# A change to a kernel

A Trainium2 kernel in raw Bass. Each change is traced through the code before it is run; then its result is given, and at the end why.

## The inputs

The reference program's inputs, by name, type and shape:

~~~text
L0_attn_hidden_states: float32 [4, 256, 512]
L0_attn_Wq: float32 [4096, 512]
L0_attn_Wk: float32 [1024, 512]
L0_attn_Wv: float32 [1024, 512]
L0_attn_Wo: float32 [512, 4096]
L0_attn_Wg: float32 [4096, 512]
L0_attn_Win: float32 [32, 512]
L0_attn_dt_bias: float32 [32]
L0_attn_A_log_bias: float32 [32]
L0_attn_gnorm_w: float32 [128]
L0_ffn_router_weight: float32 [64, 512]
L0_ffn_router_bias: float32 [64]
L0_ffn_expert_bias: float32 [64, 512]
L1_attn_in_proj_w: float32 [18560, 512]
L1_attn_conv_w: float32 [10240, 1, 4]
L1_attn_conv_b: float32 [10240]
L1_attn_dt_bias: float32 [128]
L1_attn_A_log: float32 [128]
L1_attn_D: float32 [128]
L1_attn_norm_w: float32 [8192]
L1_attn_out_proj_w: float32 [512, 8192]
L1_ffn_A: float32 [64, 16, 512]
L1_ffn_B: float32 [64, 512, 16]
L1_ffn_Wr: float32 [64, 512]
~~~

## The kernel

This version passes the check below. Parts that the changes do not touch are left out, as marked.

~~~python
from contextlib import ExitStack
import numpy as np
import concourse.bass as bass
from concourse import mybir
F32, F32R, BF16 = mybir.dt.float32, mybir.dt.float32r, mybir.dt.bfloat16
ALU = mybir.AluOpType
ACT = mybir.ActivationFunctionType
AX = mybir.AxisListType
ds = bass.ds
P = 128
NB, SEQ, HID = 4, 256, 512
TOK = NB * SEQ
NT = TOK // P
KC = HID // P
SLAB = 512
HALF = TOK // 2
EPS = 1e-5
HEAD = 32
# ... lines 19 to 21 left out
INTER = H1 * P1
# ... lines 23 to 34 left out
def alone(eng):
    eng.nop(nofuse=True)
# ... lines 37 to 44 left out
def build(nc, d, out):
    K = Core()
    with ExitStack() as ctx:
        K.sems = []
        def sem(name):
# ... lines 50 to 52 left out
        def sb(name, shape, dt=F32):
            return ctx.enter_context(nc.sbuf_tensor(name, shape, dt))
        K.X = sb("X", [P, NT, HID])
        K.XTH = sb("XTH", [P, KC, TOK], F32R)
        K.XTL = sb("XTL", [P, KC, TOK], F32R)
        K.SH = [sb(f"slab_hi{i}", [P, KC, SLAB], F32R) for i in range(2)]
        K.SL = [sb(f"slab_lo{i}", [P, KC, SLAB], F32R) for i in range(2)]
        K.RAW = [sb(f"slab_raw{i}", [P, SLAB]) for i in range(KC)]
        K.ident = sb("ident", [P, P])
        K.st6 = sb("stats", [P, NT, 6])
        K.mv = sb("mean_var", [P, NT, 2])
        K.rstd = sb("rstd", [P, NT])
        K.mhalf = sb("minus_half", [P, NT])
        def bank(name):
            return ctx.enter_context(nc.psum_tensor(name, [P, SLAB], F32))
        K.PJ = [bank("proj0"), bank("proj1")]
        K.PT = bank("turned")
        K.PD = bank("decay")
        K.PY = bank("core_y")
        K.PO = bank("core_o")
        K.raw_loaded = [sem(f"raw_loaded{c}") for c in range(KC)]
        K.hi_done, K.lo_done = sem("hi_done"), sem("lo_done")
        K.unit_done = sem("unit_done")
        K.y_ready, K.turned = sem("y_ready"), sem("turned")
        K.ot_hi, K.ot_lo = sem("ot_hi"), sem("ot_lo")
        K.slab = K.unit = K.tile = 0
        S = {n: sem(n) for n in SEMS}
        K.S = S
# ... lines 81 to 114 left out
def load_chunk(K, sp, n, c, src, width=SLAB):
    sp.wait_ge(K.lo_done, HEAD + KC * n + c - (KC - 1))
    sp.dma_start(K.RAW[c][:, 0:width], src).then_inc(K.raw_loaded[c], 16)
def split_hi(nc, K, act, n, par, c, last_unit, width=SLAB, scale=1.0):
# ... lines 119 to 125 left out
def split_lo(nc, K, dve, n, par, c, width=SLAB, scale=None):
# ... lines 127 to 134 left out
def unit(nc, K, pe, par, parts, wait_slab=None, wait_tile=None):
# ... lines 136 to 160 left out
def turn_tile(nc, K, pe, m, src, free, count, bank=None):
    bank = K.PT if bank is None else bank
    pe.wait_ge(K.y_ready, HEAD + m + 1)
    pe.wait_ge(free, HEAD + count)
# ... lines 165 to 167 left out
def tile_hi(nc, K, act, m, t, out_unit, bank=None):
# ... lines 169 to 172 left out
def tile_lo(nc, K, dve, m, t, bank=None):
# ... lines 174 to 177 left out
def setup_phase(nc, K, d):
    S = K.S
    rest = [s for s in K.sems if s is not S["loaded"] and s is not S["loaded2"]]
    with nc.Block() as block:
        @block.sync
        def _(sp):
            sp.sem_inc(S["loaded"], HEAD)
            sp.sem_inc(S["loaded2"], HEAD)
            for i, sem in enumerate((S["loaded"], S["loaded2"])):
                sp.dma_start(K.X[:, i * NT // 2:(i + 1) * NT // 2, :],
                             d["x"][i * HALF:(i + 1) * HALF, :].rearrange("(t p) n -> p t n", p=P)).then_inc(sem, 16)
# ... lines 189 to 210 left out
def first_lo(nc, K, dve, n, width):
    for c in range(KC):
        split_lo(nc, K, dve, n, n % 2, c, width=width)
def stream_stats(nc, K, t, sem):
    nc.vector.bn_stats(K.st6[:, t, :], K.X[:, t, :]).then_inc(sem, 1)
def tile_aggr(nc, K, dve, v, t):
    dve.wait_ge(K.S[f"stats_{v}"], HEAD + t + 1)
    nc.vector.bn_aggr(K.mv[:, t, :], K.st6[:, t, :]).then_inc(K.S[f"aggr_{v}"], 1)
RSTD_OF = [(0, 4), (4, 5), (5, 6), (6, 7), (7, 8)]
def tiles_rstd(nc, K, pool, v, k, ve):
# ... lines 221 to 223 left out
    nc.gpsimd.tensor_scalar(ve[:, a:b], K.mv[:, a:b, 1], EPS, None, ALU.add).then_inc(K.S[f"rs_{v}"], 1)
    pool.wait_ge(K.S[f"rs_{v}"], HEAD + 2 * k + 1)
    alone(pool)
    nc.gpsimd.tensor_tensor(K.rstd[:, a:b], ve[:, a:b], K.mhalf[:, a:b], ALU.pow).then_inc(K.S[f"rs_{v}"], 1)
# ... lines 228 to 242 left out
def tile_xt_lo(nc, K, dve, v, t, bank):
    dve.wait_ge(K.S[f"xh_{v}"], HEAD + t + 1)
    cols = slice(t * P, (t + 1) * P)
    nc.vector.tensor_tensor(K.XTL[:, :, cols], bank[:, :].rearrange("p (c n) -> p c n", c=KC),
                            K.XTH[:, :, cols].bitcast(F32), ALU.subtract).then_inc(K.S[f"xl_{v}"], 1)
def head_phase(nc, K, d, sums, dtk, upto, left):
    S = K.S
    stats, aggr, rs, xn, xnT, xh, xl = (S[f"{n}_a"] for n in ("stats", "aggr", "rs", "xn", "xnT", "xh", "xl"))
    ld, av, vv, tt, cc, st = (S[f"{n}_0"] for n in ("dt_ld", "dt_a", "dt_v", "dt_T", "dt_c", "dt_st"))
    N = K.slab
    Q4 = NT // 2
    def sb(name, shape, dt=F32):
        return K.mem.enter_context(nc.sbuf_tensor(f"hd_{name}", shape, dt))
    ve = sb("var_eps", [P, NT])
# ... lines 257 to 260 left out
    ones = sb("ones", [P, P])
# ... lines 262 to 271 left out
    def _(sp):
        first_loads(K, sp, N, d["w_dt0"], P)
        sp.dma_start(bias[:, :], d["dt_bias0"]).then_inc(ld, 16)
        sp.dma_start(alog[:, :], d["a_log0"]).then_inc(ld, 16)
# ... lines 276 to 296 left out
    K.store_sums, K.decay_turns, K.decay_copies, K.dt_unit = store_sums, decay_turns, decay_copies, dt_unit
# ... lines 298 to 312 left out
    def _(pool):
        for half in range(2):
# ... lines 315 to 317 left out
            nc.gpsimd.tensor_scalar(ve[:, a], K.mv[:, a, 1], EPS, None, ALU.add).then_inc(rs, 1)
            pool.wait_ge(rs, HEAD + 2 * half + 1)
            alone(pool)
            nc.gpsimd.tensor_tensor(K.rstd[:, a], ve[:, a], K.mhalf[:, a], ALU.pow).then_inc(rs, 1)
    @block.scalar
    def _(act):
# ... lines 324 to 331 left out
        act.wait_ge(ld, HEAD + 32)
        nc.scalar.activation(ea[:, :], alog[:, :], ACT.Exp).then_inc(av, 1)
# ... lines 334 to 339 left out
        for b in range(NB):
            act.wait_ge(K.unit_done, HEAD + (1, 1, 3, 3)[b])
            at = slice(b * H0, (b + 1) * H0)
            nc.scalar.activation(z[at, :], DTB[b // 2][at, (b % 2) * SEQ:(b % 2 + 1) * SEQ], ACT.Identity,
                                 bias=bias[at, :]).then_inc(av, 1)
        act.wait_ge(vv, HEAD + 1)
        nc.scalar.activation(e[:, :], dd[:, :], ACT.Exp).then_inc(av, 1)
        act.wait_ge(vv, HEAD + 2)
        nc.scalar.activation(dd[:, :], w[:, :], ACT.Ln).then_inc(av, 1)
        act.wait_ge(av, HEAD + LN)
        nc.scalar.activation(R[:, :], dd[:, :], ACT.Exp, scale=-1.0).then_inc(av, 1)
    @block.vector
    def _(dve):
        def made(t):
            dve.wait_ge(rs, HEAD + 2 * (t // Q4) + 2)
# ... lines 355 to 368 left out
        for half, (sem, count) in enumerate((("loaded", 16), ("loaded2", 32))):
            dve.wait_ge(S[sem], HEAD + count)
# ... lines 371 to 390 left out
        dve.wait_ge(av, HEAD + Z)
        step(nc.vector.scalar_tensor_tensor(dd[:, :], z[:, :], -1.0, z[:, :], ALU.mult, ALU.min))
        dve.wait_ge(av, HEAD + Z + 1)
# ... lines 394 to 396 left out
        dve.wait_ge(av, HEAD + LN + 1)
# ... lines 398 to 401 left out
        dve.wait_ge(av, HEAD + 1)
# ... lines 403 to 413 left out
def attention_phase(nc, K, d, sums, dtk, upto, left):
    S = K.S
# ... lines 416 to 427 left out
    with ExitStack() as mem:
        def sb(name, shape, dt=F32):
            return mem.enter_context(nc.sbuf_tensor(f"at_{name}", shape, dt))
        TB = [K.PT, K.PD]
        XN_AT = {OFF + 12: (0, 1), OFF + 13: (2, 3)}
        XT_AT = {OFF + 14: (0, 1), OFF + 15: (2, 3)}
        PS = [K.PO, mem.enter_context(nc.psum_tensor("at_scores", [P, SLAB], F32))]
        KV_FIRST = [PS[1], K.PJ[1], mem.enter_context(nc.psum_tensor("at_first_v", [P, SLAB], F32)), K.PY]
        def bank(g, s):
            return KV_FIRST[s] if g == 0 and s < 4 else K.PJ[s % 2]
# ... lines 438 to 443 left out
        ve = sb("var_eps", [P, NT])
        K.XTB = [PS[0], PS[1], PS[0], PS[1]]
# ... lines 446 to 454 left out
        K.OTH = [sb(f"oth{i}", [P, KC, P], F32R) for i in range(2)]
        K.OTL = [sb(f"otl{i}", [P, KC, P], F32R) for i in range(2)]
# ... lines 457 to 507 left out
        def _(pe):
            def pair(g, k):
# ... lines 510 to 513 left out
                js, qs = slice(jt * P, (jt + 1) * P), slice(it * P, (it + 1) * P)
# ... lines 515 to 532 left out
            def round_(g, last):
                n, m = N + 4 * g, T + NT * g
                for s, (kind, i) in enumerate(units):
                    if last:
                        for t in XT_AT.get(s, ()):
                            if t < 2:
                                pe.wait_ge(S["at_m"], HEAD + PAIRS * KV0)
                            tile_xt_turn(nc, K, pe, "b", t, XN[t], K.XTB[t], max(t - 1, 0))
# ... lines 541 to 548 left out
                    if r in TURN:
                        t = TURN.index(r)
                        free, count = (K.ot_lo, m + t - 1) if t >= 2 else (S["at_v"], 2 * g + t + 1)
                        turn_tile(nc, K, pe, m + t, GT[t % GRING], free, count, TB[t % 2])
# ... lines 553 to 600 left out
        def _(act):
# ... lines 602 to 607 left out
            def round_(g, last):
                n, u, m = N + 4 * g, U + SLOTS * g, T + NT * g
                for s, (kind, i) in enumerate(units):
# ... lines 611 to 651 left out
                    if last:
                        for t in XT_AT.get(s, ()):
                            tile_xt_hi(nc, K, act, "b", t, K.XTB[t])
# ... lines 655 to 659 left out
                    elif kind == "g":
                        act.wait_ge(K.unit_done, HEAD + u + s + 1)
                        act.wait_ge(K.turned, HEAD + m + before(i) + 1)
                        nc.scalar.activation(GT[i % GRING][:, :], K.PJ[s % 2][:, :], ACT.Tanh, scale=0.5).then_inc(S["at_th"], 1)
# ... lines 664 to 670 left out
        def _(dve):
            dve.wait_ge(S["at_ld"], HEAD + 48)
            def round_(g, last):
                n, u, m = N + 4 * g, U + SLOTS * g, T + NT * g
                for s, (kind, i) in enumerate(units):
# ... lines 676 to 682 left out
                    if r in YSLOT:
# ... lines 684 to 689 left out
                        nc.vector.tensor_reduce(ss[t % 2][:, :], SQ[t % 2][:, :].rearrange("p (h n) -> p h n", h=REP0),
                                                AX.X, ALU.add).then_inc(S["at_ss"], 1)
# ... lines 692 to 699 left out
                    if last:
                        for t in XT_AT.get(s, ()):
                            tile_xt_lo(nc, K, dve, "b", t, K.XTB[t])
# ... lines 703 to 714 left out
                    elif kind == "g":
                        dve.wait_ge(S["at_th"], HEAD + NT * g + i + 1)
                        nc.vector.scalar_tensor_tensor(GT[i % GRING][:, :], GT[i % GRING][:, :], 1.0, K.PJ[s % 2][:, :],
                                                       ALU.add, ALU.mult).then_inc(S["at_gate"], 1)
                    elif kind == "o":
                        dve.wait_ge(K.unit_done, HEAD + u + s + 1)
                        nc.vector.tensor_tensor(K.X[:, i, :], K.PJ[s % 2][:, :], K.X[:, i, :], ALU.add).then_inc(S["at_x"], 1)
                        if last:
                            dve.wait_ge(S["at_x"], HEAD + NT * g + i + 1)
                            stream_stats(nc, K, i, S["stats_b"])
                            tile_aggr(nc, K, dve, "b", i)
                    if last:
                        for t in XN_AT.get(s, ()):
                            if t == 0:
                                dve.wait_ge(S["at_rope"], HEAD + 10 * KV0)
                                dve.wait_ge(S["rs_b"], HEAD + 2)
                            nc.vector.tensor_scalar(XN[t][:, :], K.X[:, t, :], K.mv[:, t, 0:1], K.rstd[:, t:t + 1],
                                                    ALU.subtract, ALU.mult).then_inc(S["xn_b"], 1)
# ... lines 733 to 735 left out
        def _(pool):
# ... lines 737 to 742 left out
            def round_(g, last):
                m = T + NT * g
                for s, (kind, i) in enumerate(units):
                    r = s - OFF
                    if g == 0 and r in (-1, 2, 5, 8):
# ... lines 748 to 753 stand in the diff
                        alone(pool)
                        nc.gpsimd.tensor_scalar(rinv[t % 2][:, :], ss[t % 2][:, :], 4.0 / D0, 4 * EPS, ALU.mult, ALU.add).then_inc(S["at_p"], 1)
                        pool.wait_ge(S["at_p"], HEAD + 2 * (NT * g + t) + 1)
                        alone(pool)
                        nc.gpsimd.tensor_tensor(rinv[t % 2][:, :], rinv[t % 2][:, :], K.mhalf[:, 0:REP0], ALU.pow).then_inc(S["at_p"], 1)
# ... lines 759 to 779 left out
                    if kind == "k" or kind == "q":
# ... lines 781 to 783 left out
                        nc.gpsimd.tensor_tensor(ropeA[q % 3][:, :], ropeA[q % 3][:, :], ropeB[q % 2][:, :], ALU.add).then_inc(S["at_sum"], 1)
# ... lines 785 to 795 left out
def adapter_router(nc, K, d, block, mem, gates, room, XN, XTB, XT_PREV, room_read, room_reads):
    S = K.S
    av, vv, tt, xs = (S[f"{n}_1"] for n in ("rt_a", "rt_v", "rt_T", "rt_x"))
# ... lines 799 to 802 left out
    se, rs, ws = (room[:, 7, (16 + i) * NT:(17 + i) * NT] for i in range(3))
    banks = [K.PT, K.PO]
# ... lines 805 to 808 left out
    def _(pe):
# ... lines 810 to 812 left out
        for t in range(4, NT):
            tile_xt_turn(nc, K, pe, "d", t, XN[t % 4], XTB[t], XT_PREV[t])
# ... lines 815 to 817 left out
        for i in range(2):
            pe.wait_ge(av, HEAD + i + 1)
# ... lines 820 to 823 left out
    def _(act):
        def scores(half):
            act.wait_ge(K.unit_done, HEAD + U + half + 1)
            nc.scalar.activation(scT[:, half * HALF:(half + 1) * HALF], K.PJ[half][:, :], ACT.Copy).then_inc(av, 1)
        tile_xt_hi(nc, K, act, "d", 4, XTB[4])
        act.wait_ge(room_read, HEAD + room_reads)
        scores(0)
        for t in (5, 6, 7):
            tile_xt_hi(nc, K, act, "d", t, XTB[t])
        first_hi(nc, K, act, N + 1, U, SLAB)
        scores(1)
        for i in range(2):
            act.wait_ge(tt, HEAD + i + 1)
            nc.scalar.activation(LG[:, 4 * i:4 * i + 4, :], banks[i][:, :].rearrange("p (t e) -> p t e", t=4)[:, :, 0:NE],
                                 ACT.Copy).then_inc(av, 1)
        act.wait_ge(vv, HEAD + 2)
        nc.scalar.activation(E, LG, ACT.Exp).then_inc(av, 1)
    @block.vector
    def _(dve):
# ... lines 843 to 848 left out
        tile_xt_lo(nc, K, dve, "d", 4, XTB[4])
        for t in (6, 7):
            tile_xn(nc, K, dve, "d", t, XN[t % 4])
        for t in (5, 6, 7):
            tile_xt_lo(nc, K, dve, "d", t, XTB[t])
        first_lo(nc, K, dve, N + 1, SLAB)
        dve.wait_ge(av, HEAD + 4)
# ... lines 856 to 869 left out
        dve.wait_ge(av, HEAD + 5)
        step(nc.vector.scalar_tensor_tensor(R1.rearrange("p t e -> p (t e)"), R2.rearrange("p t e -> p (t e)"),
                                            NEG, E.rearrange("p t e -> p (t e)"), ALU.is_equal, ALU.mult))
        step(nc.vector.tensor_reduce(se[:, :], R1, AX.X, ALU.add))
        step(nc.vector.tensor_scalar(ws[:, :], se[:, :], 0.5, None, ALU.mult))
        step(nc.vector.reciprocal(rs[:, :], ws[:, :]))
        step(nc.vector.tensor_tensor(gates, R1, bc(rs[:, :], [P, NT, NE]), ALU.mult))
# ... lines 877 to 880 left out
def conv_taps(nc, dve, acc, bankp, taps, tap, count):
    a = acc[:, :].rearrange("p (b n) -> p b n", b=2)
    x = bankp[:, :].rearrange("p (b n) -> p b n", b=2)
    for k in range(1, 4):
        if k > 1:
            dve.wait_ge(tap, HEAD + count + k - 1)
        nc.vector.scalar_tensor_tensor(a[:, :, k:], x[:, :, 0:SEQ - k], taps[3 - k], a[:, :, k:],
                                       ALU.mult, ALU.add).then_inc(tap, 1)
# ... lines 889 to 892 left out
def middle_phase(nc, K, d, sums, dtk, signed, from_start, to_end, scratch):
    S = K.S
    R, U = K.slab, K.unit
    DTS, BC = R + 1, R + 2
# ... lines 897 to 900 left out
    def sb(name, shape, dt=F32):
        return mem.enter_context(nc.sbuf_tensor(f"md_{name}", shape, dt))
    XNB, XNC = ([sb(f"xn{i}_{v}", [P, HID]) for i in range(4)] for v in "bc")
    ve = sb("var_eps", [P, NT])
    rbias, EB, scT = sb("router_bias", [P, 1]), sb("expert_bias", [P, HID]), sb("scores_T", [P, TOK])
    LG, E, R1, R2 = (sb(n, [P, NT, NE]) for n in ("scores", "exp", "rest", "rest2"))
    top = sb("top", [P, NT, 8])
    se, rs, ws = sb("sum", [P, NT]), sb("rsum", [P, NT]), sb("wsum", [P, NT])
    wT = sb("wT", [P, SLAB])
    wr, shift, gain = (sb(n, [P, NT]) for n in ("wr", "shift", "gain"))
    z, e, w, dd, q, G, RR = (sb(f"dt{n}", [P, TOK]) for n in ("z", "e", "w", "d", "q", "G", "R"))
    ones = sb("ones", [P, P])
    bias, alog, ea = sb("bias", [P, 1]), sb("alog", [P, 1]), sb("ea", [P, 1])
    acc = [sb(f"acc{i}", [P, HALF]) for i in range(4)]
    E0, E1 = (mem.enter_context(nc.psum_tensor(f"md_bank{i}", [P, SLAB], F32)) for i in range(2))
    block = K.block
    rld, rav, rvv, rtt, rxs, rgn = (S[f"{n}_0"] for n in ("rt_ld", "rt_a", "rt_v", "rt_T", "rt_x", "rt_g"))
# ... lines 918 to 925 stand in the diff
    RING = [K.PJ[1], E0, E1, K.PY, K.PO, K.PJ[0]]
    STEPS = 9
    DT_READY, G_READY, R_READY = 8, 10, 11
    first_block = INTER // P
    SCAN_AT, Q_AT, G_AT, R_AT, STORE_AT = 14, 18, 24, 28, 15
    ROWS_AT = 20
# ... lines 932 to 938 stand in the diff
        sp.dma_start(K.CB[:, :], d["conv_b"]).then_inc(S["bc_ld"], 16)
        sp.wait_ge(S["xnT_b"], HEAD + 4)
        for i in range(2):
            sp.dma_start(EB[i * NE:(i + 1) * NE, :], d["expert_bias"]).then_inc(rld, 16)
# ... lines 943 to 967 left out
    @block.tensor
    def _(pe):
        def turn_b(t):
            tile_xt_turn(nc, K, pe, "b", t, XNB[t % 4], XTB[t], XTB_PREV[t])
# ... lines 972 to 978 stand in the diff
        def weights_turn(h):
            pe.wait_ge(rvv, HEAD + STEPS * h + 8)
            for i in range(2):
                t = 4 * h + 2 * i
                tr = nc.tensor.transpose(RTB[h][:, i * P:(i + 1) * P], R2[:, t:t + 2, :].rearrange("p t e -> p (t e)"), K.ident[:, :])
# ... lines 984 to 990 stand in the diff
                if h:
                    pe.wait_ge(rxs, HEAD + t - 3)
                rows = slice((t % 2) * NE, (t % 2 + 1) * NE)
                nc.tensor.matmul(MIX[t % 4][:, :], wT[rows, (t // 2) * P:(t // 2 + 1) * P], EB[rows, :],
                                 start=True, stop=True).then_inc(rtt, 1)
        def dt_unit(h):
            pe.wait_ge(S["xl_c"], HEAD + 4 * h + 4)
            if h:
                pe.wait_ge(av, HEAD + 2)
            unit(nc, K, pe, K.PJ[0], channel_parts(K, DTS % 2, 0, h), wait_slab=DTS)
# ... lines 1001 to 1004 left out
            tr.then_inc(tt, 1)
        pe.wait_ge(S["at_x"], HEAD + NT * KV0 - 1)
        pe.wait_ge(S["xl_b"], HEAD + 4)
# ... lines 1008 to 1015 stand in the diff
        weights_turn(0)
        mix(0)
        scores_turn(1)
        pe.wait_ge(rav, HEAD + 10)
        for t in range(4):
            turn_c(t)
        dt_unit(0)
        weights_turn(1)
        mix(1)
# ... lines 1025 to 1030 stand in the diff
                dt_unit(1)
            if u == Q_AT:
                turn(q, DT_READY, K.PT, range(4))
                turn(q, DT_READY, K.PD, range(4, NT))
            if u == G_AT:
                pe.wait_ge(cc, HEAD + 2)
                turn(G, G_READY, K.PT, range(4))
                turn(G, G_READY, K.PD, range(4, NT))
            if u == R_AT:
                pe.wait_ge(cc, HEAD + 3)
                turn(RR, R_READY, K.PT, range(0, NT, 2))
            if u == 0:
                pe.wait_ge(rav, HEAD + 12)
            elif u in (3, 4):
                pe.wait_ge(rxs, HEAD + NT)
            elif u == 5:
                pe.wait_ge(av, HEAD + 3)
            elif u >= 6:
                pe.wait_ge(S["bc_tap"], HEAD + 3 * (u - 5))
# ... lines 1050 to 1086 stand in the diff
                alone(pool)
                nc.gpsimd.tensor_tensor(K.SL[n % 2][:, c, :], K.RAW[c][:, :], K.SH[n % 2][:, c, :].bitcast(F32),
                                        ALU.subtract).then_inc(K.lo_done, 1)
        lows(BC + 1)
        pool.wait_ge(av, HEAD + 4)
        alone(pool)
        nc.gpsimd.tensor_scalar(w[:, :], e[:, :], 1.0, None, ALU.add).then_inc(vv, 1)
        pool.wait_ge(vv, HEAD + 2)
        alone(pool)
        nc.gpsimd.tensor_scalar(q[:, :], w[:, :], -1.0, None, ALU.add).then_inc(vv, 1)
# ... lines 1097 to 1101 left out
        pool.wait_ge(av, HEAD + 6)
# ... lines 1103 to 1106 left out
        nc.gpsimd.tensor_tensor(dd[:, :], dd[:, :], G[:, :], ALU.add).then_inc(vv, 1)
        for n in range(BC + 3, BC + 5):
            lows(n)
    def decay_ends(act):
        act.wait_ge(tt, HEAD + 5)
        nc.scalar.activation(to_end[:, :, :].rearrange("p b h -> p (b h)"), K.PT[:, :], ACT.Exp, scale=-1.0).then_inc(cc, 1)
# ... lines 1113 to 1116 left out
    K.decay_ends = decay_ends
    @block.scalar
    def _(act):
        def hi_b(t):
            tile_xt_hi(nc, K, act, "b", t, XTB[t])
        def hi_c(t):
            tile_xt_hi(nc, K, act, "c", t, XTC[t])
        def scores(h):
            act.wait_ge(K.unit_done, HEAD + U + h + 1)
            nc.scalar.activation(scT[:, h * HALF:(h + 1) * HALF], K.PJ[h][:, :], ACT.Identity, bias=rbias[:, :]).then_inc(rav, 1)
        def logits(h):
            act.wait_ge(rtt, HEAD + (1, 7)[h])
            nc.scalar.activation(LG[:, 4 * h:4 * h + 4, :], SCB[h][:, :].rearrange("p (t e) -> p t e", t=4)[:, :, 0:NE],
                                 ACT.Copy).then_inc(rav, 1)
        def expo(h):
            act.wait_ge(rvv, HEAD + STEPS * h + 2)
            nc.scalar.activation(E[:, 4 * h:4 * h + 4, :], LG[:, 4 * h:4 * h + 4, :], ACT.Exp).then_inc(rav, 1)
# ... lines 1134 to 1142 stand in the diff
            act.wait_ge(K.unit_done, HEAD + u_dt[h])
# ... lines 1144 to 1162 stand in the diff
        expo(1)
# ... lines 1164 to 1177 stand in the diff
                    split_hi(nc, K, act, BC + 1, (BC + 1) % 2, c, u_dt[1])
            elif u < 32 and k and c < KC:
                split_hi(nc, K, act, BC + k + 1, (BC + k + 1) % 2, c, u_bc(8 * k - 1))
            if u < 32:
                act.wait_ge(K.unit_done, HEAD + u_bc(u))
# ... lines 1183 to 1188 stand in the diff
            if u == 7:
                act.wait_ge(vv, HEAD + 1)
                nc.scalar.activation(e[:, :], dd[:, :], ACT.Exp).then_inc(av, 1)
            if u == 10:
                act.wait_ge(vv, HEAD + 2)
                nc.scalar.activation(dd[:, :], w[:, :], ACT.Ln).then_inc(av, 1)
                act.wait_ge(av, HEAD + 5)
                nc.scalar.activation(RR[:, :], dd[:, :], ACT.Exp, scale=-1.0).then_inc(av, 1)
            if u == Q_AT:
                for i, bank in enumerate((K.PT, K.PD)):
                    act.wait_ge(tt, HEAD + i + 1)
                    nc.scalar.activation(dtk[:, 4 * i:4 * i + 4, :], bank[:, :].rearrange("p (t h) -> p t h", t=4), ACT.Copy).then_inc(cc, 1)
            if u == G_AT:
                for i, bank in enumerate((K.PT, K.PD)):
                    src = bank[:, :].rearrange("p (t h) -> p t h", t=4)
                    act.wait_ge(tt, HEAD + 2 + i + 1)
                    nc.scalar.activation(signed[:, 4 * i:4 * i + 4, :], src, ACT.Copy, scale=2.0 * i - 1.0).then_inc(cc, 1)
# ... lines 1206 to 1212 stand in the diff
        def lo_c(t):
            tile_xt_lo(nc, K, dve, "c", t, XTC[t])
        done = 0
        def choose(h, i):
            nonlocal done
            a = slice(4 * h, 4 * h + 4)
            tiles = range(4 * h, 4 * h + 4)
            dve.wait_ge(rvv, HEAD + done)
            if i == 1:
                dve.wait_ge(rav, HEAD + (2, 10)[h])
                for t in tiles:
# ... lines 1224 to 1226 left out
            elif i == 3:
                dve.wait_ge(rav, HEAD + (3, 11)[h])
                for t in tiles:
                    op = nc.vector.max(top[:, t, :], E[:, t, :])
            elif i == 4:
                op = nc.vector.tensor_reduce(se[:, a], E[:, a, :], AX.X, ALU.add)
            elif i == 5:
                for t in tiles:
                    op = nc.vector.match_replace(R1[:, t, :], top[:, t, :], E[:, t, :], 0.0)
            elif i == 6:
                op = nc.vector.reciprocal(rs[:, a], se[:, a])
            elif i == 7:
                op = nc.vector.tensor_tensor(R1[:, a, :], E[:, a, :], R1[:, a, :], ALU.subtract)
            elif i == 8:
                op = nc.vector.tensor_tensor(R2[:, a, :], R1[:, a, :], bc(rs[:, a], [P, 4, NE]), ALU.mult)
            else:
# ... lines 1243 to 1248 stand in the diff
                dve.wait_ge(rxs, HEAD + t + 1)
# ... lines 1250 to 1262 stand in the diff
            blk = first_block + 4 * k + u % 4
            dve.wait_ge(S["bc_a"], HEAD + u + 1)
            conv_taps(nc, dve, acc[u % 4], RING[u % 6], [K.CW[:, blk:blk + 1, i] for i in range(3)], S["bc_tap"], 3 * u)
        made = 0
        def step(op):
            nonlocal made
            made += 1
# ... lines 1270 to 1311 stand in the diff
                dve.wait_ge(av, HEAD + 3)
                step(nc.vector.scalar_tensor_tensor(dd[:, :], z[:, :], -1.0, z[:, :], ALU.mult, ALU.min))
            if u == SCAN_AT - 1:
                made += 5
                after_last()
                step(nc.vector.scalar_tensor_tensor(q[:, :], z[:, :], 0.0, dd[:, :], ALU.max, ALU.add))
# ... lines 1318 to 1321 left out
            if u in (SCAN_AT, SCAN_AT + 1):
                after_last()
                for t in range(4 * (u - SCAN_AT), 4 * (u - SCAN_AT) + 4):
                    scan = nc.vector.tensor_tensor_scan(G[:, t * P:(t + 1) * P], ones[:, :], z[:, t * P:(t + 1) * P],
                                                        0.0, ALU.mult, ALU.add)
# ... lines 1327 to 1336 left out
def mixer_phase(nc, K, d, sums, scratch, dtk, signed, from_start, to_end, out):
    S = K.S
# ... lines 1339 to 1355 left out
    gain = 1.0 / (INTER // G1)
# ... lines 1357 to 1359 left out
    with ExitStack() as mem:
        def sb(name, shape, dt=F32):
            return mem.enter_context(nc.sbuf_tensor(f"mx_{name}", shape, dt))
        PX = mem.enter_context(nc.psum_tensor("mx_normed", [P, SLAB], F32))
        PD = [K.PD, mem.enter_context(nc.psum_tensor("mx_decay1", [P, SLAB], F32))]
        TB = [K.PT, PX]
        def turned_in(last, s, t):
            return K.PT if last and s == 1 and t == 7 else TB[t % 2]
        XTB = [PX, PD[0], PD[1], PX, PD[0], PD[1], PX, PD[0]]
        XB_FIRST = [PD[1], K.PJ[0], K.PJ[1], K.PY, PD[1], K.PJ[0], K.PJ[1], K.PY]
        XB_LATER = [K.PJ[0], PD[1], K.PJ[1], K.PY, PD[1], K.PJ[0], K.PJ[1], K.PY]
# ... lines 1371 to 1388 left out
        K.OTH = [sb(f"oth{i}", [P, KC, P], F32R) for i in range(2)]
        K.OTL = [sb(f"otl{i}", [P, KC, P], F32R) for i in range(2)]
        GB, tri, DB, NW = K.GB, K.tri, K.DB, K.NW
        SSQ, ms, R1 = sb("ssq", [P, 2, NT]), sb("ms", [P, NT]), sb("r1", [P, NT])
        ve = sb("var_eps", [P, NT])
# ... lines 1394 to 1427 left out
        def _(pe):
            def product(q, s, t):
# ... lines 1430 to 1435 left out
                for h in range(HH1):
                    for e in range(COLS):
                        part = slice(e * P // COLS, (e + 1) * P // COLS)
# ... lines 1439 to 1441 left out
                if t % 2:
# ... lines 1443 to 1446 left out
                    nc.tensor.matmul(K.PO[:, :], CBL[:, b, :], XDH[b % 2][:, :, :], start=True, stop=False)
                    nc.tensor.matmul(K.PO[:, :], CBH[:, b, :], XDL[:, :, :], start=False, stop=False)
                    nc.tensor.matmul(K.PO[:, :], CBH[:, b, :], XDH[b % 2][:, :, :], start=False, stop=True).then_inc(S["mx_pof"], 1)
            def half(g, s, last):
                q = 2 * g + s
                n, m = N + 3 * q, T + NT * q
                for sl, (kind, i) in enumerate(units):
                    r = sl - OFF
                    if last and s == 1:
                        for t in XT_AT.get(sl, ()):
                            tile_xt_turn(nc, K, pe, "d", t, XN[t % 4], XTB[t], XT_PREV[t])
                    if r in TURN:
                        t = TURN.index(r)
                        free, count = (K.ot_lo, m + t - 1) if t >= 2 else (S["mx_hs"], NT * q + 8)
                        if last and s == 1 and t == 7:
                            count = m + 7
                        turn_tile(nc, K, pe, m + t, GT[t % GRING], free, count, turned_in(last, s, t))
# ... lines 1464 to 1475 left out
                    if s == 0 and sl in (4, 6):
# ... lines 1477 to 1481 left out
                        for k in range(4):
                            tk = slice((4 * i4 + k) * P, (4 * i4 + k + 1) * P)
                            mm = nc.tensor.matmul(K.PO[:, k * P:(k + 1) * P], BT[:, tk], CT[:, tk], start=True, stop=True)
                        mm.then_inc(S["mx_a"], 1)
                    if s == 0 and sl == 8:
                        pe.wait_ge(S["mx_cb"], HEAD + 2 * g + 2)
                        for b in range(NB):
                            mm = nc.tensor.matmul(K.PO[:, b * P:(b + 1) * P], BT[:, 2 * b * P:(2 * b + 1) * P],
# ... lines 1490 to 1524 left out
        def _(act):
            act.wait_ge(S["dt_st_1"], HEAD + 16)
            act.wait_ge(S["mx_ld"], HEAD + 48)
            def half(g, s, last):
                q = 2 * g + s
                n, u0, m = N + 3 * q, U + SLOTS * q, T + NT * q
                for sl, (kind, i) in enumerate(units):
# ... lines 1532 to 1554 left out
                    if s == 0 and sl == 8:
                        act.wait_ge(S["mx_a"], HEAD + 3 * g + 3)
                        nc.scalar.activation(CBH[:, :, :].rearrange("p b n -> p (b n)"), K.PO[:, :], ACT.Copy).then_inc(S["mx_bt"], 1)
                    if r in SCORE1:
# ... lines 1559 to 1563 left out
                        for k in range(2):
# ... lines 1565 to 1568 left out
                            for h in range(4):
                                at, head = PD[k][:, h * P:(h + 1) * P], ds(HH1 * q + 4 * k + h, 1)
# ... lines 1571 to 1574 left out
                            if t >= 4:
                                rl.then_inc(S["mx_rl"], 1)
                                act.wait_ge(S["mx_rl"], HEAD + 8 * q + 2 * (t - 4) + k + 1)
                                ex = nc.scalar.activation(PD[k][:, :], PD[k][:, :], ACT.Exp, scale=-1.0)
# ... lines 1579 to 1584 left out
                    if last and s == 1:
                        for t in XT_AT.get(sl, ()):
                            tile_xt_hi(nc, K, act, "d", t, XTB[t])
# ... lines 1588 to 1595 left out
                    elif kind == "g":
                        act.wait_ge(K.unit_done, HEAD + u0 + sl + 1)
                        act.wait_ge(K.turned, HEAD + m + before(i) + 1)
                        nc.scalar.activation(GT[i % GRING][:, :], K.PJ[sl % 2][:, :], ACT.Tanh, scale=0.5).then_inc(S["mx_gth"], 1)
                    elif s == 0:
                        act.wait_ge(K.unit_done, HEAD + u0 + sl + 1)
                        act.wait_ge(S["mx_x"], HEAD + NT * g)
                        nc.scalar.activation(ACC[:, i, :], K.PJ[sl % 2][:, :], ACT.Copy).then_inc(S["mx_acc0"], 1)
# ... lines 1604 to 1617 left out
        def _(dve):
            dve.wait_ge(S["mx_ld"], HEAD + 48)
            dve.wait_ge(K.lo_done, HEAD + KC * (N + 1))
            def half(g, s, last):
                q = 2 * g + s
                n, u0, m = N + 3 * q, U + SLOTS * q, T + NT * q
                for sl, (kind, i) in enumerate(units):
# ... lines 1625 to 1631 left out
                    if s == 0 and sl in (4, 6):
                        i4 = (sl - 4) // 2
                        dve.wait_ge(S["mx_a"], HEAD + 3 * g + i4 + 1)
                        nc.vector.tensor_tensor(CBM[:, 4 * i4:4 * i4 + 4, :], K.PO[:, :].rearrange("p (t n) -> p t n", t=4),
                                                tri[:, :].unsqueeze(1).broadcast_to([P, 4, P]), ALU.mult).then_inc(S["mx_cb"], 1)
                    if r in YSLOT:
# ... lines 1638 to 1641 left out
                        nc.vector.tensor_tensor(HD[t % 2][:, :], K.PY[:, :], HD[t % 2][:, :], ALU.add).then_inc(S["mx_yb"], 1)
# ... lines 1643 to 1664 left out
                    if 1 + POOL_SILU <= sl < 9:
# ... lines 1666 to 1668 left out
                        nc.vector.scalar_tensor_tensor(a, TH[(sl - 1) % 2][:, :], 1.0, a, ALU.add, ALU.mult).then_inc(S["mx_cm"], 1)
# ... lines 1670 to 1677 left out
                    if kind == "g":
                        dve.wait_ge(S["mx_gth"], HEAD + NT * q + i + 1)
                        nc.vector.scalar_tensor_tensor(GT[i % GRING][:, :], GT[i % GRING][:, :], 1.0, K.PJ[sl % 2][:, :],
                                                       ALU.add, ALU.mult).then_inc(S["mx_gate"], 1)
                    elif kind == "o" and s == 1:
                        dve.wait_ge(K.unit_done, HEAD + u0 + sl + 1)
                        dve.wait_ge(S["mx_acc0"], HEAD + NT * g + i + 1)
                        nc.vector.tensor_tensor(ACC[:, i, :], K.PJ[sl % 2][:, :], ACC[:, i, :], ALU.add).then_inc(S["mx_acc1"], 1)
                        dve.wait_ge(S["mx_acc1"], HEAD + NT * g + i + 1)
                        dve.wait_ge(S["mx_rs"], HEAD + 3 * (NT * g + i + 1))
                        nc.vector.scalar_tensor_tensor(K.X[:, i, :], ACC[:, i, :], R1[:, i:i + 1], K.X[:, i, :],
                                                       ALU.mult, ALU.add).then_inc(S["mx_x"], 1)
# ... lines 1690 to 1702 left out
        def _(pool):
            pool.wait_ge(S["mx_ld"], HEAD + 48)
            def half(g, s, last):
# ... lines 1706 to 1708 left out
                for sl in range(SLOTS):
# ... lines 1710 to 1716 left out
                    if 1 <= sl < 1 + POOL_SILU:
# ... lines 1718 to 1724 left out
                        nc.gpsimd.tensor_tensor(a, w, a, ALU.add).then_inc(S["mx_cm"], 1)
# ... lines 1726 to 1737 left out
                    if r in YSLOT:
# ... lines 1739 to 1741 left out
                        if t % 2:
                            pool.wait_ge(S["mx_to"], HEAD + NB * q + b + 1)
                            alone(pool)
                            nc.gpsimd.tensor_tensor(HD[t % 2][:, :], HD[t % 2][:, :], TO[:, :], ALU.add).then_inc(S["mx_sum"], 1)
# ... lines 1746 to 1749 left out
                    if s == 1 and r in TURN:
# ... lines 1751 to 1753 left out
                        nc.gpsimd.tensor_tensor(ms[:, t:t + 1], SSQ[:, 0, t:t + 1], SSQ[:, 1, t:t + 1], ALU.add).then_inc(S["mx_rs"], 1)
                        pool.wait_ge(S["mx_rs"], HEAD + 3 * (NT * g + t) + 1)
                        alone(pool)
                        nc.gpsimd.tensor_scalar(ms[:, t:t + 1], ms[:, t:t + 1], gain, 4 * EPS, ALU.mult, ALU.add).then_inc(S["mx_rs"], 1)
# ... lines 1758 to 1760 left out
                        nc.gpsimd.tensor_tensor(R1[:, t:t + 1], ms[:, t:t + 1], K.mhalf[:, 0:1], ALU.pow).then_inc(S["mx_rs"], 1)
# ... lines 1762 to 1793 left out
def adapter_phase(nc, K, d, gates, out, block, GT, first_banks):
    S = K.S
# ... lines 1796 to 1853 left out
    def _(dve):
        dve.wait_ge(S["mx_q"], HEAD + 2 * NT * G1)
        for h in range(2):
            n, u0, m = N + 2 * h, U + SLOTS * h, T + NT * h
            for s, (kind, i) in enumerate(ORDER_AD[h]):
# ... lines 1859 to 1870 left out
                else:
                    nc.vector.tensor_tensor(K.X[:, i, :], bank(h, s)[:, :], K.X[:, i, :], ALU.add).then_inc(S["ad_gate"], 1)
# ... lines 1873 to 1925 left out
~~~

## The check

Each version is built for the chip and then run in the instruction-level simulator with its race detector on. The run must end, and the outputs must be finite and agree with the reference within bounds. A version can fail by a data race, a semaphore race, a deadlock, NaN or inf, wrong values, a read of memory that it has not written, or a refusal by the build. The simulator fills memory that was never written with NaN and refuses most reads of bytes that still belong to an earlier tile. The race detector takes semaphore waits and drains, with what follows from them, as order. Queue order serves between TensorE's matmuls and transposes, except in the row-tile case below; on another engine it does not order a compute instruction's write after an earlier compute instruction's read, whatever the distance. It also counts as data races, when nothing orders them, two engines on one PSUM bank and 32-partition quadrant, reads included; two matmuls from different row tiles of one tiling mode into one bank and quadrant; and two Pool instructions in which different Q7 cores both read or both write the same 16 partitions, the cores being counted from each operand's start partition. A wait on an engine's compute instruction covers its earlier compute instructions. Most reads of SBUF or PSUM bytes last written under another tensor's name are refused, padding included.

## Change 1, to the kernel above

~~~diff
--- before.py
+++ after.py
@@ -748,6 +748,13 @@
                         row_cut(0, (r + 1) // 3)
                     if last and r == 12:
                         tiles_rstd(nc, K, pool, "b", 0, ve)
+                    if last and r == 15:
+                        pool.wait_ge(S["aggr_b"], HEAD + 7)
+                        alone(pool)
+                        nc.gpsimd.tensor_scalar(ve[:, 4:7], K.mv[:, 4:7, 1], EPS, None, ALU.add).then_inc(S["rs_b"], 1)
+                        pool.wait_ge(S["rs_b"], HEAD + 3)
+                        alone(pool)
+                        nc.gpsimd.tensor_tensor(K.rstd[:, 4:7], ve[:, 4:7], K.mhalf[:, 4:7], ALU.pow).then_inc(S["rs_b"], 1)
                     if r in YSLOT:
                         t = YSLOT.index(r)
                         pool.wait_ge(S["at_ss"], HEAD + NT * g + t + 1)
@@ -918,8 +925,8 @@
     ld, av, vv, tt, cc, st = (S[f"{n}_1"] for n in ("dt_ld", "dt_a", "dt_v", "dt_T", "dt_c", "dt_st"))
     XTB = K.XTB[0:4] + [K.PY, K.PO, K.PD, K.PY]
     XTB_PREV = [0, 0, 0, 0, 4, 4, 4, 5]
-    XTC = [E0, E1, K.PJ[0], K.PJ[1], K.PD, K.PT, K.PD, K.PT]
-    XTC_PREV = [0, 0, 0, 0, 0, 0, 5, 6]
+    XTC = [E0, E1, K.PJ[0], K.PJ[1], K.PD, K.PT, K.PO, K.PJ[0]]
+    XTC_PREV = [0, 0, 0, 0, 4, 4, 4, 4]
     SCB = [K.PT, E0]
     RTB = [E1, K.PJ[1]]
     MIX = [K.PY, K.PO, K.PD, K.PT]
@@ -932,7 +939,7 @@
     @block.sync
     def _(sp):
         sp.wait_ge(S["at_y"], HEAD + NT * KV0)
-        sp.dma_start(rbias[:, :], d["router_bias"]).then_inc(rld, 16)
+        sp.dma_start(rbias[:, :], d["router_bias"]).then_inc(ld, 16)
         sp.dma_start(bias[:, :], d["dt_bias1"]).then_inc(ld, 16)
         sp.dma_start(alog[:, :], d["a_log1"]).then_inc(ld, 16)
         sp.dma_start(K.CW[:, :, :], d["conv_w"]).then_inc(S["bc_ld"], 16)
@@ -972,7 +979,7 @@
         def turn_c(t):
             tile_xt_turn(nc, K, pe, "c", t, XNC[t % 4], XTC[t], XTC_PREV[t])
         def scores_turn(h):
-            pe.wait_ge(rav, HEAD + (1, 5)[h])
+            pe.wait_ge(rav, HEAD + (1, 7)[h])
             for t in range(4):
                 tr = nc.tensor.transpose(SCB[h][:, t * P:(t + 1) * P], scT[:, (4 * h + t) * P:(4 * h + t + 1) * P], K.ident[:, :])
             tr.then_inc(rtt, 1)
@@ -984,7 +991,7 @@
             tr.then_inc(rtt, 1)
         def mix(h):
             pe.wait_ge(rav, HEAD + (4, 12)[h])
-            pe.wait_ge(rld, HEAD + 48)
+            pe.wait_ge(rld, HEAD + 32)
             if h == 0:
                 pe.wait_ge(S["xl_b"], HEAD + NT)
             for t in range(4 * h, 4 * h + 4):
@@ -1008,8 +1015,8 @@
         unit(nc, K, pe, K.PJ[0], channel_parts(K, R % 2, 0, 0), wait_slab=R)
         turn_b(4)
         turn_b(5)
+        turn_b(6)
         scores_turn(0)
-        turn_b(6)
         turn_b(7)
         pe.wait_ge(S["xl_b"], HEAD + NT)
         unit(nc, K, pe, K.PJ[1], channel_parts(K, R % 2, 0, 1), wait_slab=R)
@@ -1025,6 +1032,7 @@
         for u in range(32):
             if u == 3:
                 pe.wait_ge(rxs, HEAD + NT)
+                pe.wait_ge(av, HEAD + 2)
                 for t in range(4, NT):
                     turn_c(t)
             if u == 4:
@@ -1050,37 +1058,17 @@
             unit(nc, K, pe, RING[u % 6], channel_parts(K, (BC + u // 8) % 2, u % 4, u // 4 % 2), wait_slab=BC + u // 8)
     @block.gpsimd
     def _(pool):
-        def rstd(v, k):
-            a, b = 4 * k, 4 * k + 4
+        def rstd(v, a, b, count):
             sem = S[f"rs_{v}"]
             pool.wait_ge(S[f"aggr_{v}"], HEAD + b)
             alone(pool)
             nc.gpsimd.tensor_scalar(ve[:, a:b], K.mv[:, a:b, 1], EPS, None, ALU.add).then_inc(sem, 1)
-            pool.wait_ge(sem, HEAD + 2 * k + 1)
+            pool.wait_ge(sem, HEAD + count + 1)
             alone(pool)
             nc.gpsimd.tensor_tensor(K.rstd[:, a:b], ve[:, a:b], K.mhalf[:, a:b], ALU.pow).then_inc(sem, 1)
-        def gains(h):
-            a = slice(4 * h, 4 * h + 4)
-            pool.wait_ge(rvv, HEAD + STEPS * h + 9)
-            pool.wait_ge(S["rs_b"], HEAD + 2 * h + 2)
-            alone(pool)
-            nc.gpsimd.tensor_tensor(ws[:, a], ws[:, a], rs[:, a], ALU.mult).then_inc(rgn, 1)
-            pool.wait_ge(rgn, HEAD + 5 * h + 1)
-            alone(pool)
-            nc.gpsimd.tensor_tensor(wr[:, a], ws[:, a], K.rstd[:, a], ALU.mult).then_inc(rgn, 1)
-            pool.wait_ge(rgn, HEAD + 5 * h + 2)
-            alone(pool)
-            nc.gpsimd.tensor_scalar(gain[:, a], wr[:, a], 1.0, None, ALU.add).then_inc(rgn, 1)
-            alone(pool)
-            nc.gpsimd.tensor_tensor(shift[:, a], wr[:, a], K.mv[:, a, 0], ALU.mult).then_inc(rgn, 1)
-            pool.wait_ge(rgn, HEAD + 5 * h + 4)
-            alone(pool)
-            nc.gpsimd.tensor_scalar(shift[:, a], shift[:, a], -1.0, None, ALU.mult).then_inc(rgn, 1)
-        rstd("b", 1)
-        gains(0)
-        rstd("c", 0)
-        gains(1)
-        rstd("c", 1)
+        rstd("b", 7, 8, 4)
+        for k in range(4):
+            rstd("c", 2 * k, 2 * k + 2, 2 * k)
         def lows(n):
             for c in range(KC):
                 pool.wait_ge(K.hi_done, HEAD + KC * n + c + 1)
@@ -1134,9 +1122,9 @@
         def weights(h):
             act.wait_ge(rtt, HEAD + (2, 8)[h])
             nc.scalar.activation(wT[:, h * 2 * P:(h + 1) * 2 * P], RTB[h][:, 0:2 * P], ACT.Copy).then_inc(rav, 1)
-        def scaled(h):
-            act.wait_ge(rgn, HEAD + 5 * h + 5)
-            for t in range(4 * h, 4 * h + 4):
+        def scaled(h, tiles):
+            act.wait_ge(rgn, HEAD + 4 * h + 4)
+            for t in tiles:
                 nc.scalar.activation(K.X[:, t, :], K.X[:, t, :], ACT.Identity, bias=shift[:, t:t + 1],
                                      scale=gain[:, t:t + 1]).then_inc(rav, 1)
         def z_half(h):
@@ -1144,19 +1132,19 @@
             nc.scalar.activation(z[:, h * HALF:(h + 1) * HALF], K.PJ[0][:, :], ACT.Identity, bias=bias[:, :]).then_inc(av, 1)
         for c in range(KC):
             split_hi(nc, K, act, DTS, DTS % 2, c, U, width=P)
-        act.wait_ge(ld, HEAD + 32)
+        act.wait_ge(ld, HEAD + 48)
         nc.scalar.activation(ea[:, :], alog[:, :], ACT.Exp).then_inc(av, 1)
-        act.wait_ge(rld, HEAD + 48)
         scores(0)
         hi_b(4)
         hi_b(5)
+        hi_b(6)
         logits(0)
-        hi_b(6)
         hi_b(7)
         expo(0)
         weights(0)
+        scaled(0, (0, 1))
         scores(1)
-        scaled(0)
+        scaled(0, (2, 3))
         logits(1)
         for c in range(KC):
             split_hi(nc, K, act, BC, BC % 2, c, U + 2)
@@ -1164,14 +1152,11 @@
         for t in range(4):
             hi_c(t)
         weights(1)
-        scaled(1)
+        scaled(1, range(4, NT))
         z_half(0)
         act.wait_ge(S["bc_w"], HEAD + 1)
         for u in range(33):
             k, c = divmod(u, 8)
-            if u == 3:
-                for t in range(4, NT):
-                    hi_c(t)
             if u == 4:
                 z_half(1)
                 for c in range(KC):
@@ -1183,6 +1168,9 @@
                 act.wait_ge(S[f"bc_st{u % 4}"], HEAD + 16 * (u // 4))
                 blk = first_block + 4 * k + u % 4
                 conv_start(nc, act, acc[u % 4], RING[u % 6], K.CW[:, blk:blk + 1, 3], K.CB[:, blk:blk + 1], S["bc_a"])
+            if u == 2:
+                for t in range(4, NT):
+                    hi_c(t)
             if u > 0:
                 act.wait_ge(S["bc_tap"], HEAD + 3 * u)
                 nc.scalar.activation(acc[(u - 1) % 4][:, :], acc[(u - 1) % 4][:, :], ACT.Silu, scale=2.0).then_inc(S["bc_cm"], 1)
@@ -1206,7 +1194,7 @@
     @block.vector
     def _(dve):
         def xn_c(t):
-            dve.wait_ge(S["rs_c"], HEAD + 2 * (t // 4) + 2)
+            dve.wait_ge(S["rs_c"], HEAD + 2 * (t // 2) + 2)
             dve.wait_ge(S["xnT_c"], HEAD + t - 3)
             nc.vector.tensor_scalar(XNC[t % 4][:, :], K.X[:, t, :], K.mv[:, t, 0:1], K.rstd[:, t:t + 1],
                                     ALU.subtract, ALU.mult).then_inc(S["xn_c"], 1)
@@ -1243,6 +1231,16 @@
                 op = nc.vector.tensor_reduce(ws[:, a], top[:, a, :], AX.X, ALU.add)
             done += 1
             op.then_inc(rvv, 1)
+        def gains(h):
+            a = slice(4 * h, 4 * h + 4)
+            dve.wait_ge(rvv, HEAD + done)
+            dve.wait_ge(S["rs_b"], HEAD + 4 * h + 2)
+            nc.vector.tensor_tensor(ws[:, a], ws[:, a], rs[:, a], ALU.mult).then_inc(rgn, 1)
+            dve.wait_ge(rgn, HEAD + 4 * h + 1)
+            nc.vector.tensor_tensor(wr[:, a], ws[:, a], K.rstd[:, a], ALU.mult).then_inc(rgn, 1)
+            dve.wait_ge(rgn, HEAD + 4 * h + 2)
+            nc.vector.tensor_scalar(gain[:, a], wr[:, a], 1.0, None, ALU.add).then_inc(rgn, 1)
+            nc.vector.scalar_tensor_tensor(shift[:, a], wr[:, a], -1.0, K.mv[:, a, 0], ALU.mult, ALU.mult).then_inc(rgn, 1)
         def update(h):
             tiles = range(4 * h, 4 * h + 4)
             def stats(t):
@@ -1250,13 +1248,16 @@
                 stream_stats(nc, K, t, S["stats_c"])
             for t in tiles:
                 x = K.X[:, t, :]
-                dve.wait_ge(rav, HEAD + (6 + t if h == 0 else 13 + t - 4))
+                dve.wait_ge(rav, HEAD + ((5, 6, 8, 9)[t] if h == 0 else 13 + t - 4))
                 dve.wait_ge(rtt, HEAD + (3 + t if h == 0 else 9 + t - 4))
                 nc.vector.tensor_tensor(x, MIX[t % 4][:, :], x, ALU.add).then_inc(rxs, 1)
                 if t % 4:
                     stats(t - 1)
+                if t % 4 == 2:
+                    for p in (t - 2, t - 1):
+                        tile_aggr(nc, K, dve, "c", p)
             stats(4 * h + 3)
-            for t in tiles:
+            for t in (4 * h + 2, 4 * h + 3):
                 tile_aggr(nc, K, dve, "c", t)
         def taps(u):
             k = u // 8
@@ -1270,42 +1271,49 @@
             op.then_inc(vv, 1)
         def after_last():
             dve.wait_ge(vv, HEAD + made)
-        for t in range(4, NT):
-            dve.wait_ge(S["rs_b"], HEAD + 4)
+        def xn_b(t):
+            dve.wait_ge(S["rs_b"], HEAD + (6 if t == 7 else 4))
             nc.vector.tensor_scalar(XNB[t % 4][:, :], K.X[:, t, :], K.mv[:, t, 0:1], K.rstd[:, t:t + 1],
                                     ALU.subtract, ALU.mult).then_inc(S["xn_b"], 1)
-        nc.vector.memset(ones[:, :], 1.0)
-        first_lo(nc, K, dve, DTS, P)
-        for t in range(4, 6):
-            tile_xt_lo(nc, K, dve, "b", t, XTB[t])
+        for t in range(4, 7):
+            xn_b(t)
+        tile_xt_lo(nc, K, dve, "b", 4, XTB[4])
+        xn_b(7)
+        tile_xt_lo(nc, K, dve, "b", 5, XTB[5])
         choose(0, 1)
         choose(0, 2)
         for t in range(6, NT):
             tile_xt_lo(nc, K, dve, "b", t, XTB[t])
         for i in range(3, STEPS + 1):
             choose(0, i)
+        gains(0)
+        nc.vector.memset(ones[:, :], 1.0)
+        first_lo(nc, K, dve, DTS, P)
         dve.wait_ge(S["bc_ld"], HEAD + 32)
         nc.vector.tensor_scalar(K.CW[:, :, :], K.CW[:, :, :], 0.5, None, ALU.mult)
         nc.vector.tensor_scalar(K.CB[:, :], K.CB[:, :], 0.5, None, ALU.mult).then_inc(S["bc_w"], 1)
         update(0)
+        xn_c(0)
+        xn_c(1)
         choose(1, 1)
         choose(1, 2)
-        for t in range(4):
-            xn_c(t)
+        xn_c(2)
+        xn_c(3)
         for i in (3, 4):
             choose(1, i)
         for t in range(4):
             lo_c(t)
         for i in (5, 6, 7, 8, 9):
             choose(1, i)
+        gains(1)
         first_lo(nc, K, dve, BC, SLAB)
         update(1)
         taps(0)
         for t in range(4, NT):
             xn_c(t)
-        taps(1)
         for t in range(4, NT):
             lo_c(t)
+        taps(1)
         for u in range(2, 32):
             taps(u)
             if u == 6:
~~~

### Trace

1. The hunks in order.
- Attention Pool: at `last and r == 15`, rstd for tiles 4..6, two `rs_b` increments, waits `aggr_b` 7 and `rs_b` 3.
- Middle banks: `XTC[6]`, `XTC[7]` become `K.PO`, `K.PJ[0]`; `XTC_PREV` becomes 4,4,4,4 for tiles 4..7.
- SP: the `rbias` load counts on `ld`, not `rld`.
- PE: `scores_turn(1)` waits `rav` 7; `mix` waits `rld` 32; `turn_b(6)` goes before `scores_turn(0)`; at u == 3 a wait `av` 2 is added.
- Pool: `rstd` takes ranges; `gains` leaves Pool.
- ACT: `scaled` is split in two, `hi_b(6)` moves up, `hi_c(4..7)` moves to u == 2 after `conv_start`, `ld` wait 48.
- DVE: `xn_c` count per pair, `gains` added, `update` with early aggr, order changes, `taps(1)` after `lo_c`.

2. `rs_b` counts. `tiles_rstd` k=0 gives 1, 2. The new pair waits `rs_b` 3 after its first increment and gives 3, 4. `rstd("b", 7, 8, 4)` waits `aggr_b` 8, gives 5, waits 5, gives 6. `xn_b` waits 4 for tiles 4..6 and 6 for tile 7. `gains(0)` waits 2 and `gains(1)` waits 6. All match. `ve` in attention has NT columns, so 4:7 fits. Does slot r == 15 exist, and can `aggr_b` 7 be reached by then? `XN_AT` and `XT_AT` use slots up to OFF+15, so r = 15 exists. The order of `units` is left out. DVE makes aggr i in its "o" unit; in the same slot `at_x` is NT*KV0-1 before the PE phase change, which fits the seventh "o" at or before slot OFF+15. Tile 7's `YSLOT` entry should lie earlier, since the o units consume turned tiles. YSLOT is not printed, which leaves a small uncertainty.

3. `rld`, `ld`. `rld` receives the two EB loads: 32, `mix` waits 32. `ld` receives rbias, bias, alog: 48, ACT waits 48 before `ea` and `scores(0)`, whose `bias=rbias` is thereby covered. Another waiter on `ld` at 32 would be a semaphore race; the only printed one is ACT's.

4. `rav` in new ACT order: scores(0)=1, logits(0)=2, expo(0)=3, weights(0)=4, scaled 0,1 = 5,6, scores(1)=7, scaled 2,3 = 8,9, logits(1)=10, expo(1)=11, weights(1)=12, scaled 4..7 = 13..16. `scores_turn(1)` at 7 is right; `mix(0)` 4, choose 2/10 and 3/11, `mix(1)` 12 and `(5, 6, 8, 9)[t]`, 13+t-4 match. PE `pe.wait_ge(rav, HEAD + 10)` before turn_c(0..3) waits for logits(1), freeing E0 = SCB[1]; u == 0 waits 12 for RTB[1]=PJ[1].

5. `rtt`: scores_turn(0)=1, weights_turn(0)=2, mix(0)=3..6, scores_turn(1)=7, weights_turn(1)=8, mix(1)=9..12. Unchanged. Deadlock question at the new `scaled(0,(0,1))`: it needs `rgn` 4, which `gains(0)` on DVE supplies after choose(0,9), `rs_b` 2. PE's mix(0) needs `rav` 4 and `xl_b` 8; DVE's lo_b(7) precedes choose(0,3). No cycle. `scores(1)` needs the second unit on PJ[1], issued after `turn_b(7)` and `xl_b` 8. DVE update(0) needs `rav` 8, 9, after scores(1). That closes as well.

6. `rgn` per half: 1, 2, 3, 4; waits 4h+1, 4h+2; `scaled` waits 4h+4. The shift is the fourth increment on in-order DVE, so both gain and shift are complete. `wr * -1 * mean` equals the old shift. In `gains`, `dve.wait_ge(rvv, HEAD + done)` covers ws and rs. Scalar and AP forms are legal on VectorE. K.rstd columns 0..3 for v="b" are rewritten by `rstd("c", 0, 2, 0)`: Pool waits `aggr_c` 2, after update(0) stats on DVE, after gains(0) read them. For columns 4..7, `rstd("c",4,6,..)` waits `aggr_c` 6, from update(1), after gains(1) on DVE. K.mv likewise: bn_aggr "c" overwrites mv[t] on DVE after the DVE gains read. Is that same-engine write after read ordered by a wait? `tile_aggr` waits `stats_c`, whose instruction follows gains, and a wait covers earlier ones. Good.

7. XNB reads of mv and rstd by xn_b on DVE are also earlier in the same queue. XNB[t%4] are four distinct buffers for 4..7. `turn_b(6)` uses XTB[6]=PD, prev 4: PE waits `xl_b` as coded. PD last held attention's TB[1] and turned tiles; before, turn_b(6) came only after scores_turn(0), which waited `rav` 1. PE had already waited `at_x` NT*KV0-1 and `xl_b` 4. The final attention turned tile 7 goes to TB[1]=PD, read by ot_hi/ot_lo for tile 7. `XTB_PREV[6]=4` requires `xl_b` 4 only, which DVE finishes in slot OFF+15. Are tile_hi/tile_lo of tile 7 before that? The last "o" unit needs the split of tile 7, which reads PD, so PE has passed it by then, and the later units are queued behind it. `unit`'s own wait is left out; the printed `wait_tile` argument carries it. DVE runs xn_b(6) before lo_b(4), so turn_b(6) has its input.

8. XTC banks. At u == 3 PE waits `rxs` 8, so DVE has read MIX in PD, PT, PO. `av` 2 is z_half(0)'s read of PJ[0] (av 1 is `ea`). Tiles 0..3, of which tile 2 is on PJ[0], were split by `xl_c` 4, which dt_unit(0) waited for. Unit 3 writes PY. At u == 4 `dt_unit(1)` waits `xl_c` 8 before writing PJ[0], and unit 4 into PO follows on the same PE queue. Unit 5 into PJ[0] waits `av` 3.

9. Cycle question around u == 2. ACT runs conv_start(2), then hi_c(4..7), then waits `bc_tap` 6. DVE runs taps(0), xn_c(4..7), lo_c(4..7), taps(1). PE needs only unit 2, `rxs`, `av` 2 and xn_c to turn. taps(0) needs conv_start(0). Nothing waits on taps(1) before hi_c; ACT at u == 1 waits only `bc_tap` 3. The chain runs forward.

10. XTH/XTL columns of tiles 4..7 are rewritten during units 0..3, which read half 0 (`u // 4 % 2`). Their last half-1 reader, scores unit 1, completed before `scores(1)`. No overlap.

11. Statistics. In `update(0)` at t = 2, stats(1) is issued, then aggr 0, 1; stats(2), stats(3), aggr 2, 3 follow. Pool gives `rs_c` 2, 4, 6, 8; xn_c waits 2, 2, 4, 4, 6, 6, 8, 8. xn_c(0) before choose(1,1) needs Pool only, whose earlier rstd("b",7,8) has its input. Pool's second write of `ve[:, 7]` follows waits on later Pool instructions, which cover the old read.

12. `first_lo(DTS)` and the memset move later but stay before update(0); dt_unit(0) comes later on PE, after `xl_c` 4. The slab loads behind them are not needed by ACT until after logits(1), and DVE reaches first_lo(DTS) before anything that depends on logits(1).

13. Weighing: counts, bank reuse and cross-engine order close in every printed place. The riskiest new access is turn_c(7) into PJ[0], closed by `pe.wait_ge(av, HEAD + 2)` before it and `xl_c` 8 after it. The left-out slot order around Pool's r == 15 wait remains a modest doubt. The forecast is a pass.

Verdict before the run: it passes the check (chance of passing: 80 in 100).

### Result

The version passed the check. It also gave the right result on a Trainium2 chip.

## Why change 1 passed

A near version deadlocked:

~~~text
DeadlockException: Deadlock detected!
simulate(): machine quiescent with 22 timeline(s) still parked — deadlock:
  core 0 I-11347: parked on SemWait { wait: SyncWait { sync_type: semaphore, id: 196, ant_name: Some("bc_cm"), wait_mode: sem_ge_imm, wait_value: Some(34), wait_reg: None }, receive_overhead_ns: 0 }
  core 0 I-11663: parked on SemWait { wait: SyncWait { sync_type: semaphore, id: 133, ant_name: Some("xl_c"), wait_mode: sem_ge_imm, wait_value: Some(40), wait_reg: None }, receive_overhead_ns: 12 }
[cut]
~~~

From that version to this one:

~~~diff
--- before.py
+++ after.py
@@ -1158,7 +1158,4 @@
         for u in range(33):
             k, c = divmod(u, 8)
-            if u == 3:
-                for t in range(4, NT):
-                    hi_c(t)
             if u == 4:
                 z_half(1)
@@ -1172,4 +1169,7 @@
                 blk = first_block + 4 * k + u % 4
                 conv_start(nc, act, acc[u % 4], RING[u % 6], K.CW[:, blk:blk + 1, 3], K.CB[:, blk:blk + 1], S["bc_a"])
+            if u == 2:
+                for t in range(4, NT):
+                    hi_c(t)
             if u > 0:
                 act.wait_ge(S["bc_tap"], HEAD + 3 * u)
~~~

The easiest place to break was the ring between ACT and DVE around unit 2. DVE now runs `lo_c(t)` for tiles 4 to 7 before `taps(1)`, and `tile_xt_lo` waits on `xh_c`, which `hi_c` must supply. ACT at u == 2 waits `bc_tap` at HEAD + 6, which only `taps(1)` completes. The line that keeps this right is `if u == 2:` with `hi_c(t)`, placed after `conv_start` and before that wait.

The near version held `hi_c(t)` under `if u == 3:`. ACT then stops at u == 2 waiting for `taps(1)`, DVE stops in `lo_c(4)` waiting for `hi_c(4)`, and neither can move. The message fits. `xl_c` 40 is HEAD + 8, the wait of `dt_unit(1)` on tiles 4 to 7. `bc_cm` 34 is HEAD + 2, whose increment is the Silu that follows ACT's `bc_tap` 6 wait. The ACT and DVE waits are likely among the cut lines.

PE needs no later ACT work for these turns. They precede unit 3 in its queue, and their `rxs` and `av` 2 waits are met by then. The deciding rule comes from the code: each queue runs in order, so an increment must not sit behind a wait that depends on it.

The trace in hindsight. The forecast was right. Step 9 decided it: it walked ACT, DVE and PE around u == 2 and recounted `bc_tap` 3 and 6 correctly, though step 13 named `turn_c(7)` into `K.PJ[0]` as the riskiest place.

Step 6 has a false detail: "columns 0..3 for v="b" are rewritten by `rstd("c", 0, 2, 0)`". That call writes columns 0 and 1; `rstd("c", 2, 4, 2)` writes 2 and 3 after `aggr_c` 4. Likewise the call for 4 to 6 writes only columns 4 and 5. The ordering conclusion stands.

Step 2's slot order and step 7's tile 7 split rested partly on left-out lines. The run settles the doubt about Pool's `aggr_b` 7 wait at r == 15.

To carry over. When one engine's work is moved ahead of a step that another engine waits for, check that the other engine issues the inputs of the moved work before that wait. Here `hi_c` had to precede ACT's `bc_tap` wait once `lo_c` preceded `taps(1)`.
